# A change to a kernel

A Trainium2 kernel in raw Bass. Each change is traced through the code before it is run; then its result is given, and at the end why.

## The inputs

From the reference program:

~~~python
kernel_name = 'mk_adaln_d1_jaxref_r4_bcd5c7'
~~~

The reference program's inputs, by name, type and shape:

~~~text
L0_attn_x: float32 [16, 1024, 256]
L0_attn_Wq: float32 [256, 256]
L0_attn_Wk: float32 [256, 256]
L0_attn_Wv: float32 [256, 256]
L0_attn_Wo: float32 [256, 256]
L0_attn_b_o: float32 [256]
L0_attn_rel_k_emb: float32 [65, 16]
L0_attn_rel_v_emb: float32 [65, 16]
L0_ffn_w_router: float32 [256]
L0_ffn_W1: float32 [256, 1024]
L0_ffn_b1: float32 [1024]
L0_ffn_W2: float32 [1024, 256]
L0_ffn_b2: float32 [256]
L0_c: float32 [16, 256]
L0_wmod: float32 [256, 1536]
~~~

## The kernel

This version passes the check below. Parts that the changes do not touch are left out, as marked.

~~~python
from contextlib import ExitStack
import concourse.bass as bass
from concourse import mybir
F32 = mybir.dt.float32
BF16 = mybir.dt.bfloat16
ALU = mybir.AluOpType
ACT = mybir.ActivationFunctionType
AX = mybir.AxisListType.X
P = 128
B, S, D = 16, 1024, 256
H, DK = 16, 16
R = 32
NR = 2 * R + 1
KT = D // P
NB = S // P
HB = 4
NG = H // HB
CH = 512
NC = S // CH
XW = P + 2 * R
# ... lines 21 to 27 left out
ROWS = 6 * DK
M_ROWS = ROWS + 2
C_ROWS = ROWS + 5
def scratch(nc):
    def t(name, shape, dt=F32):
        return nc.dram_tensor(name, shape, dt).ap()
    return dict(
        mod_row=t("mod_row", [B, 4 * D]),
        mod_col=t("mod_col", [B, P, 2 * KT]),
# ... lines 37 to 43 stand in the diff
def setup_project(nc, io, dr, w):
    with ExitStack() as ctx:
        def tmp(name, shape, dt=F32):
            return ctx.enter_context(nc.sbuf_tensor(name, shape, dt))
        wnat = tmp("wnat", [P, 3, KT, D])
        cT = tmp("cT", [P, KT, B])
        cth = tmp("cth", [P, KT, B])
        csl = tmp("csl", [P, KT, B])
# ... lines 52 to 65 left out
        dve = ctx.enter_context(nc.semaphore("dve_step"))
# ... lines 67 to 133 left out
        def _(v):
# ... lines 135 to 143 left out
            for n, name in enumerate(("wqT", "wkT")):
                for kt in range(KT):
                    src = pt[n * KT + kt][:, 0:D].rearrange("k (g h d) -> k g d h", g=NG, h=HB)
# ... lines 147 to 175 left out
def project(nc, io, dr, w, nbatch=B):
    with ExitStack() as ctx:
        def sb(name, shape, dt=F32):
            return ctx.enter_context(nc.sbuf_tensor(name, shape, dt))
        def sem(name):
            return ctx.enter_context(nc.semaphore(name))
# ... lines 182 to 188 left out
        nrm = sb("nrm", [P, NB, D])
        hT = sb("hT", [P, 2, KT, S])
        part1 = sb("part1", [P, 2, 5, S], BF16)
# ... lines 192 to 198 stand in the diff
        x_in = [sem(f"x_in{i}") for i in range(2)]
        m_in = [sem(f"m_in{i}") for i in range(2)]
        x_free, m_free = sem("x_free"), sem("m_free")
# ... lines 202 to 204 left out
        part1_ok, rest_ok, rest_free = sem("part1_ok"), sem("rest_ok"), sem("rest_free")
        pool_step, dve_step = sem("pool_step"), sem("dve_step2")
        parts_ok, parts_free = sem("parts_ok"), sem("parts_free")
# ... lines 208 to 214 stand in the diff
        bank = lambda f: ps[f % NP_]
        STORES = 3 * (QK // 2) + 3
        def load(sp, b, p):
            sp.dma_start(xin[:, p], io["x"][bass.ds(b, 1)].rearrange("o (t p) d -> p (o t) d", p=P)).then_inc(x_in[p], 16)
            sp.dma_start(mcol[:, p], dr["mod_col"][bass.ds(b, 1)].rearrange("o p c -> (o p) c")).then_inc(m_in[p], 16)
        @blk.sync
        def _(sp):
            load(sp, 0, 0)
            def step(b, p, last):
# ... lines 224 to 232 left out
                for m in range(QK // 2):
                    sp.wait_ge(parts_ok, 2 * (m + 1))
                    dst = dr["q"] if m < KT else dr["k"]
                    for n, part in enumerate((part1, part2, part3)):
                        to = dst[bass.ds(b * NG + m % KT * 2, 2), n].rearrange("g d (h t) -> g (d h) t", h=HB)
                        sp.dma_start(to, part[:, p, m]).then_inc(parts_out[p], 16)
                sp.wait_ge(parts_ok, QK + NC)
                for n, part in enumerate((part1, part2, part3)):
                    to = dr["c"][bass.ds(b * NG, NG), 2 + n].rearrange("g (h t) -> g h t", h=HB)
                    sp.dma_start(to, part[0:H, p, 4]).then_inc(parts_out[p], 16)
                sp.sem_inc(parts_ok, -(QK + NC))
                for f in range(NB // 2):
# ... lines 245 to 251 stand in the diff
                sp.sem_inc(parts_out[p], 16 * STORES)
            sp.sem_inc(x_free, 1)
            sp.sem_inc(m_free, 1)
# ... lines 255 to 259 left out
            step(nbatch - 1, 1, True)
            for p in range(2):
# ... lines 262 to 270 stand in the diff
                v.wait_ge(x_in[p], 16)
                v.sem_inc(x_in[p], -16)
                for t in range(NB):
                    v.bn_stats(stats[:, t], xin[:, p, t]).then_inc(dve_step, 1)
                v.wait_ge(dve_step, NB)
                for t in range(NB):
                    v.bn_aggr(mv[:, t], stats[:, t]).then_inc(dve_step, 1)
                v.wait_ge(dve_step, 2 * NB)
                v.tensor_scalar(veps[:], mv[:, :, 1], EPS, None, ALU.add).then_inc(var_ok, 1)
                v.wait_ge(rstd_ok, 1)
                v.sem_inc(rstd_ok, -1)
                v.scalar_tensor_tensor(nmr[:], mv[:, :, 0], -1.0, rstd[:], ALU.mult, ALU.mult).then_inc(dve_step, 1)
                v.wait_ge(dve_step, 2 * NB + 1)
# ... lines 284 to 294 left out
            def step(p, last):
                if not last:
                    norm(1 - p, False)
                for f in range(QK + NC):
# ... lines 299 to 303 left out
                    first = part1[0:rows, p, f // 2, col:col + CH]
                    if QK // 2 <= f < QK:
                        v.scalar_tensor_tensor(rest[0:rows, f % 2], bank(f)[0:rows, :], w["rk_col"][:, 0:1], first,
                                               ALU.add, ALU.subtract).then_inc(rest_ok, 1)
                    else:
                        v.tensor_tensor(rest[0:rows, f % 2], bank(f)[0:rows, :], first, ALU.subtract).then_inc(rest_ok, 1)
# ... lines 310 to 312 left out
                for f in range(NB // 2):
                    v.wait_ge(v_full, f + 1)
                    v.wait_ge(v_out[f % 2], 32)
                    v.sem_inc(v_out[f % 2], -32)
# ... lines 317 to 323 stand in the diff
                    v.sem_inc(v_ok, 1)
                v.sem_inc(dve_step, -NB)
# ... lines 326 to 340 left out
            def step(p, last):
                if not last:
                    root()
                for f in range(QK + NC):
                    rows = P if f < QK else H
                    col = f % NC * CH
                    second = part2[0:rows, p, f // 2, col:col + CH]
                    pool.wait_ge(rest_ok, f + 1)
                    pool.sem_inc(ps_free, 1)
                    pool.tensor_copy(second, rest[0:rows, f % 2]).then_inc(pool_step, 1)
                    pool.wait_ge(pool_step, 2 * f + 1)
                    pool.tensor_tensor(part3[0:rows, p, f // 2, col:col + CH], rest[0:rows, f % 2], second,
                                       ALU.subtract).then_inc(pool_step, 1)
                    pool.wait_ge(pool_step, 2 * f + 2)
                    pool.sem_inc(rest_free, 1)
                    pool.sem_inc(parts_ok, 1)
                pool.sem_inc(rest_ok, -(QK + NC))
                pool.sem_inc(pool_step, -2 * (QK + NC))
# ... lines 359 to 366 left out
        def _(act):
            def turn(n, p):
                kt, half = n % KT, n // KT
# ... lines 370 to 384 left out
            def step(p, last):
                act.wait_ge(parts_free, 1)
                act.sem_inc(parts_free, -1)
                if not last:
                    first_use(1 - p)
                for f in range(QK + NC):
                    split(f, p)
                    if f < 2 * KT and not last:
                        turn(f, 1 - p)
                if not last:
                    act.sem_inc(tp_full, -2 * KT)
                act.sem_inc(qkc_full, -(QK + NC))
# ... lines 397 to 407 left out
        def _(pe):
# ... lines 409 to 415 left out
            def fill(f, p):
# ... lines 417 to 429 left out
                for k in range(2):
                    t = 2 * (f - QK - NC) + k
                    for kt in range(KT):
                        mm = pe.matmul(bank(f)[:, k * D:(k + 1) * D], hT[:, p, kt, t * P:(t + 1) * P], w["wvT"][:, kt, :],
# ... lines 434 to 454 left out
            def step(p, last):
                for f in range(FILLS):
                    bank_free(f)
                    fill(f, p)
                    if f < 2 * KT and not last:
                        if f == 0:
                            pe.wait_ge(normed, 1)
                        turn(f)
                if not last:
                    pe.wait_ge(tp_free, 2 * KT)
                    pe.sem_inc(tp_free, -2 * KT)
                    pe.sem_inc(normed, -1)
                    pe.sem_inc(nrm_free, 1)
                    pe.sem_inc(m_free, 1)
# ... lines 469 to 476 left out
XA = XW - R
TA = XA + P - 1
TB = R + P - 1
def window(jb, c):
    lo, hi = max(jb * P - R, c * CH), min(jb * P + P + R, (c + 1) * CH)
    return (lo, hi) if lo < hi else None
def pieces(jb, c):
    lo, hi, at = c * CH, (c + 1) * CH, jb * P
    found = []
    if lo < at:
        found.append((1, lo, min(hi, at)))
# ... lines 488 to 501 stand in the diff
            return ctx.enter_context(nc.sbuf_tensor(name, shape, dt))
        rkT = tmp("rkT", [DK, NR])
        tab = tmp("tab", [DK, TA + TB])
        tp1, tp2, tp3 = (tmp(f"tabp{i}", [DK, TA + TB], BF16) for i in range(3))
# ... lines 506 to 508 left out
        pool_step = ctx.enter_context(nc.semaphore("const_step"))
# ... lines 510 to 533 left out
        def _(v):
# ... lines 535 to 542 left out
            far = rkT[:, NR - 1:NR]
# ... lines 544 to 551 left out
            for r, (lo, hi) in enumerate(((0, XA), (XA, XW))):
                done(v.tensor_tensor(w["rvt"][:, lo:hi], w["rvt"][:, lo:hi],
                                     rvb[:, r].unsqueeze(1).broadcast_to([P, hi - lo, DK]), ALU.subtract))
            done(v.tensor_copy(w["identb"][:], w["ident"][:]))
def attend(nc, dr, w, ngroups=B * NG):
    with ExitStack() as ctx:
        def sb(name, shape, dt=F32):
            return ctx.enter_context(nc.sbuf_tensor(name, shape, dt))
# ... lines 560 to 599 stand in the diff
        def load_qk(sp, g, b3):
            def rows(src, to, lo, parts):
                n = len(parts)
                step = parts[1] - parts[0] if n > 1 else 1
                take = src[bass.ds(g, 1), parts[0]:parts[-1] + 1:step].rearrange("o n d t -> (o n) d t")
                sp.dma_start(to[lo:lo + n * DK, b3], take).then_inc(qk_in[b3], 16)
            rows(dr["q"], qpk, 0, Q_PARTS[0:3])
            rows(dr["q"], qpk, 3 * DK, Q_PARTS[3:5])
            rows(dr["q"], qpk, 5 * DK, Q_PARTS[5:6])
            for n in range(3):
# ... lines 610 to 616 stand in the diff
            sp.sem_inc(m_ok, -1)
# ... lines 618 to 685 stand in the diff
                    lo, hi = (c * CH, min((c + 1) * CH, (ib + 1) * P)) if j == 0 else (max(c * CH, (ib + 1) * P), (c + 1) * CH)
                    rows = (ROWS, C_ROWS)[j]
                    if lo < hi:
                        mms.append((out[:, lo - c * CH:hi - c * CH], qpk[0:rows, b3, at:at + P],
# ... lines 690 to 708 stand in the diff
                    mm = pe.matmul(out[:, lo - c * CH:hi - c * CH], kpk[0:rows, b3, at:at + P],
                                   qpk[0:rows, b3, h * S + lo:h * S + hi], start=(n == 0), stop=True,
                                   skip_group_check=True)
                mm.then_inc(st_win if WIN[t // HB] else st_plain, 1)
            def values(q, b2):
                jb, c = QUADS[q]
# ... lines 715 to 772 stand in the diff
                            pe.wait_ge(dh_ok, DF)
# ... lines 774 to 827 stand in the diff
                    if t % HB == 0 and q >= RING:
                        ring_free(q - RING)
                    if WIN[q]:
                        n_win += 1
                        act.wait_ge(added, n_win)
# ... lines 833 to 888 stand in the diff
                    if WIN[t // HB]:
                        n_win += 1
# ... lines 891 to 956 stand in the diff
        wop = ctx.enter_context(nc.sbuf_tensor("wop", [P, KT, H, 32], F32))
        pt = [ctx.enter_context(nc.psum_tensor(f"wo_t{i}", [P, CH], F32)) for i in range(2)]
        loaded, const_step = ctx.enter_context(nc.semaphore("ffn_in")), ctx.enter_context(nc.semaphore("ffn_const"))
# ... lines 960 to 985 left out
        def _(pe):
            pe.wait_ge(loaded, 16 * (N_WO + 5))
            for hg in range(NG):
                for t in range(KT):
                    mm = pe.transpose(pt[hg // 2][:, hg % 2 * D + t * P:hg % 2 * D + (t + 1) * P],
# ... lines 991 to 1000 left out
def ffn(nc, io, dr, out, w, nbatch=B):
    with ExitStack() as ctx:
        def sb(name, shape, dt=F32):
            return ctx.enter_context(nc.sbuf_tensor(name, shape, dt))
        def sem(name):
            return ctx.enter_context(nc.semaphore(name))
# ... lines 1007 to 1027 left out
        bank = [ctx.enter_context(nc.psum_tensor(f"pf{i}", [P, CH], F32)) for i in range(8)]
# ... lines 1029 to 1044 left out
        var_ok, rstd_ok = sem("var_ok2"), sem("rstd_ok2")
        dve_step, act_step, pool_step = sem("dve_step4"), sem("act_step4"), sem("pool_step4")
# ... lines 1047 to 1068 left out
            def step(b, p, left):
                if left >= 2:
                    sp.wait_ge(x_used, 1)
                    sp.sem_inc(x_used, -1)
                    load(b + 2)
                for f in range(NF):
                    sp.wait_ge(o_ok, f + 1)
                    sp.dma_start(out[bass.ds(b, 1), 2 * f * P:(2 * f + 2) * P].rearrange("o (t p) d -> p (o t) d", p=P),
                                 x1[:, p, 2 * f:2 * f + 2]).then_inc(o_out[p], 16)
                sp.sem_inc(o_ok, -NF)
                if left >= 2:
                    sp.wait_ge(mr_used, 1)
                    sp.sem_inc(mr_used, -1)
                    load_rows(b + 2, p)
# ... lines 1083 to 1141 left out
            def step(b, p, left):
                up()
                pe.wait_ge(sbc_pe, NC)
                pe.sem_inc(sbc_pe, -NC)
                if left >= 1:
                    project()
                down()
                if left >= 1:
                    turn_and_score()
# ... lines 1151 to 1171 left out
            def step(b, p, left):
                for u in range(NU):
                    c, ft = u // FT, u % FT
                    act.wait_ge(up_full, u + 1)
                    act.activation(gT[:, ft, c * CH:(c + 1) * CH], bank[UP + u % 2][:, :], ACT.Gelu_apprx_tanh,
                                   bias=w["b1c"][:, ft:ft + 1]).then_inc(gelu_ok, 1)
                    if u == 3:
                        act.wait_ge(scol_ok, 1)
                        act.sem_inc(scol_ok, -1)
                        act.activation(th[:], scol[:], ACT.Tanh, scale=0.5).then_inc(th_ok, 1)
                act.sem_inc(up_full, -NU)
                if left >= 1:
                    turned()
# ... lines 1185 to 1219 left out
                    go(v.scalar_tensor_tensor(junk[:, lo:hi], sbc[:, lo:hi], s, w["before"][:], ALU.is_equal, ALU.mult,
                                              accum_out=cnt[:, t, 3:4]))
# ... lines 1222 to 1293 left out
            def step(b, p, left):
                ranks()
                if left >= 1:
                    residual_and_norm(1 - p)
                update(p)
                restart()
# ... lines 1300 to 1333 left out
    dr = scratch(nc)
    with ExitStack() as ctx:
        ident = ctx.enter_context(nc.sbuf_tensor("ident", [P, P], F32))
        with ExitStack() as c1:
            def sb(name, shape, dt=F32):
                return c1.enter_context(nc.sbuf_tensor(name, shape, dt))
# ... lines 1340 to 1345 left out
            def sb(name, shape, dt=F32):
                return c2.enter_context(nc.sbuf_tensor(name, shape, dt))
            w = dict(ident=ident, identb=sb("identb", [P, P], BF16), qpk=sb("qpk", [C_ROWS, 3, HB * S], BF16),
                     kpk=sb("kpk", [C_ROWS, 3, HB * S], BF16), rkp=sb("rkp", [ROWS, TA + TB], BF16),
                     rvt=sb("rvt", [P, XW, DK]), spread=sb("spread", [HB, P]))
# ... lines 1351 to 1353 left out
            def sb(name, shape, dt=F32):
                return c3.enter_context(nc.sbuf_tensor(name, shape, dt))
# ... lines 1356 to 1377 left out
~~~

## The check

Each version is built for the chip and then run in the instruction-level simulator with its race detector on. The run must end, and the outputs must be finite and agree with the reference within bounds. A version can fail by a data race, a semaphore race, a deadlock, NaN or inf, wrong values, a read of memory that it has not written, or a refusal by the build. The simulator fills memory that was never written with NaN and refuses most reads of bytes that still belong to an earlier tile.

## Change 1, to the kernel above

~~~diff
--- before.py
+++ after.py
@@ -37,7 +37,7 @@
         q=t("q_parts", [B * NG, 3, DK, HB * S], BF16),
         k=t("k_parts", [B * NG, 3, DK, HB * S], BF16),
         c=t("c_parts", [B * NG, 5, HB * S], BF16),
-        v=t("v_both", [B * NG, NB, P, 2 * HB * 32]),
+        v=t("v_both", [B * NG, NB, P, DK * 2 * HB]),
         ctx=t("ctx", [B * NG, P, S]),
         relv=t("relv_ext", [XW + P, DK]),
     )
@@ -192,7 +192,7 @@
         part2 = sb("part2", [P, 2, 5, S], BF16)
         part3 = sb("part3", [P, 2, 5, S], BF16)
         rest = sb("rest", [P, 2, CH])
-        vout = sb("vout", [P, 2, 2, NG, 2, HB, 32])
+        vout = sb("vout", [P, 2, 2, NG, DK, 2, HB])
         NP_ = 7
         ps = [ctx.enter_context(nc.psum_tensor(f"ps{i}", [P, CH], F32)) for i in range(NP_)]
         tp = ctx.enter_context(nc.psum_tensor("tp", [P, CH], F32))
@@ -208,7 +208,7 @@
         parts_out = [sem(f"parts_out{i}") for i in range(2)]
         v_ok = sem("v_ok")
         v_out = [sem(f"v_out{i}") for i in range(2)]
-        ones_ok, var_ok, rstd_ok = sem("ones_ok"), sem("var_ok"), sem("rstd_ok")
+        var_ok, rstd_ok = sem("var_ok"), sem("rstd_ok")
         blk = ctx.enter_context(nc.Block())
         QK = 8
         FILLS = QK + NC + NB // 2
@@ -245,7 +245,7 @@
                     sp.wait_ge(v_ok, f + 1)
                     for k in range(2):
                         to = dr["v"][bass.ds(b * NG, NG), 2 * f + k].rearrange("g p c -> p g c")
-                        sp.dma_start(to, vout[:, f % 2, k].rearrange("p g r h c -> p g (r h c)")
+                        sp.dma_start(to, vout[:, f % 2, k].rearrange("p g d r h -> p g (d r h)")
                                      ).then_inc(v_out[f % 2], 16)
                 sp.sem_inc(v_ok, -(NB // 2))
             for p in range(2):
@@ -262,9 +262,6 @@
                 sp.wait_ge(parts_out[p], 16 * STORES)
         @blk.vector
         def _(v):
-            for r in range(2):
-                v.memset(vout[:, r, :, :, :, :, DK:32].rearrange("p k g r h c -> p (k g r h) c"), 1.0).then_inc(ones_ok, 1)
-            v.wait_ge(ones_ok, 2)
             for r in range(2):
                 v.sem_inc(v_out[r], 32)
             def norm(p, first):
@@ -317,7 +314,7 @@
                     src = bank(QK + NC + f)[:, :].rearrange("p (g h d) -> p g h d", g=2 * NG, h=HB)
                     for r in range(2):
                         add = w["rv_bc"][:, r].unsqueeze(1).unsqueeze(1).broadcast_to([P, 2 * NG, HB, DK])
-                        to = vout[:, f % 2, :, :, r, :, 0:DK].rearrange("p k g h d -> p (k g) h d")
+                        to = vout[:, f % 2, :, :, :, r].rearrange("p k g d h -> p (k g) h d")
                         v.tensor_tensor(to, src, add, ALU.add).then_inc(dve_step, 1)
                     v.wait_ge(dve_step, 2 * (f + 1))
                     v.sem_inc(ps_v_free, 1)
@@ -488,14 +485,24 @@
     if hi > at:
         found.append((0, max(lo, at), hi))
     return found
-QUADS = [(jb, c) for jb in range(NB) for c in range(NC)]
+NEAR = [(jb, c) for jb in range(NB) for c in range(NC) if window(jb, c)]
+FAR = [(jb, c) for jb in range(NB) for c in range(NC) if not window(jb, c)]
+QUADS = []
+for n, near in enumerate(NEAR):
+    QUADS.append(near)
+    if n % 3 == 0 and len(FAR) > 2:
+        QUADS.append(FAR.pop(0))
+QUADS += FAR
 NQ = len(QUADS)
 WIN = [window(jb, c) is not None for jb, c in QUADS]
+FIRST = [q == min(k for k in range(NQ) if QUADS[k][1] == QUADS[q][1]) for q in range(NQ)]
 NWIN = sum(WIN)
 NT = NQ * HB
 RING = 3
 XF = CH // (HB * NB)
 DF = XW // XF
+JOIN_AT, INVERT_AT, SPREAD_AT = 3, 9, (13, 16)
+TABLE_AT = {19 + f * 43 // DF: f for f in range(DF)}
 def setup_attend(nc, io, dr, w):
     with ExitStack() as ctx:
         def tmp(name, shape, dt=F32):
@@ -560,40 +567,38 @@
         def sem(name):
             return ctx.enter_context(nc.semaphore(name))
         qpk, kpk = w["qpk"], w["kpk"]
-        vs = sb("vs", [P, 2, NB, 2, HB * 32])
-        dt = sb("dt", [P, 2, HB, NB, XW])
-        dh = sb("dh", [P, HB, NB, XW], BF16)
+        vs = sb("vs", [P, 2, NB, DK + 1, 2 * HB])
+        dt = sb("dt", [P, 3, HB, NB, XW])
+        dh = sb("dh", [P, 2, HB, NB, XW], BF16)
         prob = sb("prob", [P, RING * HB, CH])
         tmax = sb("tmax", [P, HB * NB, NC])
         rmax = sb("rmax", [P, HB * NB])
         m1 = sb("m1", [HB * NB, P], BF16)
         m2 = sb("m2", [HB * NB, P], BF16)
         ctxs = sb("ctxs", [P, S])
+        relvs = sb("relvs", [P, R, HB, NB])
         rs = sb("rs", [P, HB * S // P])
         rr = sb("rr", [P, HB * S // P])
         rrow = sb("rrow", [HB, S])
         pp = ctx.enter_context(nc.psum_tensor("pp", [P, 8 * CH], F32))
         bank = lambda n: pp[:, n * CH:(n + 1) * CH]
         ctxT = pp[:, 0:2 * CH]
-        S_BANK, ST_BANK, M_BANK = 2, 4, 7
-        relvT = pp[:, 4 * CH:6 * CH].rearrange("p (a h i) -> p a h i", h=HB, i=NB)
-        bc = pp[:, 6 * CH:8 * CH]
-        D_BANKS = (2, 3, 0, 1)
+        S_BANKS, ST_BANKS, RELV_BANK, SPARE = (2, 3), (6, 4, 5), 4, 7
         qk_in = [sem(f"qk_in{i}") for i in range(3)]
         v_in = [sem(f"v_in{i}") for i in range(2)]
         s_full, s_free = sem("s_full"), sem("s_free")
         st_win, st_plain, added = sem("st_win"), sem("st_plain"), sem("added")
         exp_ok = sem("exp_ok")
         pv_win, pv_plain, win_ok = sem("pv_win"), sem("pv_plain"), sem("win_ok")
-        pwin_ok, ctx_full = sem("pwin_ok"), sem("ctx_full")
-        ctx_pe, ctx_dve, ctx_sp = sem("ctx_pe"), sem("ctx_dve"), sem("ctx_sp")
+        pwin_ok = sem("pwin_ok")
+        ctx_full, ctx_pe, ctx_sp = sem("ctx_full"), sem("ctx_pe"), sem("ctx_sp")
         ctxs_free, ctx_out = sem("ctxs_free"), sem("ctx_out")
         rmax_ok, mT_full, m_ok, m_in = sem("rmax_ok"), sem("mT_full"), sem("m_ok"), sem("m_in")
-        relv_full, relv_free = sem("relv_full"), sem("relv_free")
+        relv_full, relv_free, relvs_ok = sem("relv_full"), sem("relv_free"), sem("relvs_ok")
         rs_in, rr_ok, rrow_in = sem("rs_in"), sem("rr_ok"), sem("rrow_in")
         bc_full, bc_free, ctxn_ok = sem("bc_full"), sem("bc_free"), sem("ctxn_ok")
-        d_full, d_out, dh_ok = sem("d_full"), sem("d_out"), sem("dh_ok")
-        bufs_free = sem("bufs_free")
+        d_full, dh_ok = sem("d_full"), sem("dh_ok")
+        bufs_free, ones_ok = sem("bufs_free"), sem("ones_ok3")
         dve_step, pool_step, act_step = sem("dve_step3"), sem("pool_step3"), sem("act_step3")
         blk = ctx.enter_context(nc.Block())
         N_QK = 7
@@ -610,7 +615,7 @@
                 rows(dr["k"], kpk, 2 * n * DK, K_PARTS[2 * n:2 * n + 2])
             sp.dma_start(qpk[ROWS:C_ROWS, b3], dr["c"][bass.ds(g, 1)].rearrange("o r t -> (o r) t")).then_inc(qk_in[b3], 16)
         def load_v(sp, g, b2):
-            sp.dma_start(vs[:, b2].rearrange("p j r c -> p j (r c)"),
+            sp.dma_start(vs[:, b2, :, 0:DK].rearrange("p j r c -> p j (r c)"),
                          dr["v"][bass.ds(g, 1)].rearrange("o j p c -> p (o j) c")).then_inc(v_in[b2], 16)
         def send_m(sp, b3):
             sp.wait_ge(m_ok, 1)
@@ -618,68 +623,71 @@
             for n, m in enumerate((m1, m2)):
                 sp.dma_start(qpk[ROWS + n:ROWS + n + 1, b3], m[:]).then_inc(m_in, 16)
         def run_steps(eng, step):
+            step(0, 0, True, 3)
             n = (ngroups - 4) // 6 * 6
             if n:
                 with eng.Fori(0, n // 6) as turn:
-                    for i in range(6):
-                        step(turn * 6 + i, i, 3)
-            for g in range(n, ngroups):
-                step(g, g % 6, min(3, ngroups - 1 - g))
+                    for k in range(1, 7):
+                        step(turn * 6 + k, k % 6, False, 3)
+            for g in range(n + 1, ngroups):
+                step(g, g % 6, False, min(3, ngroups - 1 - g))
         @blk.sync
         def _(sp):
             for g in range(3):
                 load_qk(sp, g, g)
             for g in range(2):
                 load_v(sp, g, g)
-            sp.sem_inc(ctx_out, 16)
             send_m(sp, 0)
-            def step(g, i, left):
-                sp.wait_ge(ctx_out, 16)
-                sp.sem_inc(ctx_out, -16)
-                sp.sem_inc(ctxs_free, 1)
-                if left >= 1:
-                    send_m(sp, (i + 1) % 3)
+            def finish(g):
                 sp.wait_ge(ctx_sp, 1)
                 sp.sem_inc(ctx_sp, -1)
                 sp.dma_start(rs[:], ctxs[DK:P:32, :]).then_inc(rs_in, 16)
                 sp.wait_ge(rr_ok, 1)
                 sp.sem_inc(rr_ok, -1)
                 sp.dma_start(rrow[:], rr[:]).then_inc(rrow_in, 16)
+                sp.wait_ge(ctxn_ok, NC)
+                sp.sem_inc(ctxn_ok, -NC)
+                sp.dma_start(dr["ctx"][bass.ds(g, 1)].rearrange("o p t -> (o p) t"), ctxs[:]).then_inc(ctx_out, 16)
+                sp.wait_ge(ctx_out, 16)
+                sp.sem_inc(ctx_out, -16)
+            def step(g, i, first, left):
+                if not first:
+                    finish(g - 1)
+                sp.sem_inc(ctxs_free, 1)
+                if left >= 1:
+                    send_m(sp, (i + 1) % 3)
                 if left >= 2:
                     sp.wait_ge(bufs_free, 1)
                     sp.sem_inc(bufs_free, -1)
                     if left >= 3:
                         load_qk(sp, g + 3, i % 3)
                     load_v(sp, g + 2, i % 2)
-                sp.wait_ge(ctxn_ok, 2)
-                sp.sem_inc(ctxn_ok, -2)
-                sp.dma_start(dr["ctx"][bass.ds(g, 1)].rearrange("o p t -> (o p) t"), ctxs[:]).then_inc(ctx_out, 16)
             run_steps(sp, step)
-            sp.wait_ge(ctx_out, 16)
+            finish(ngroups - 1)
         @blk.tensor
         def _(pe):
-            def tables(b3):
-                pe.wait_ge(qk_in[b3], 16 * N_QK)
-                pe.sem_inc(qk_in[b3], -16 * N_QK)
+            def table(f, b3):
                 q = qpk[0:ROWS, b3].rearrange("r (h j a) -> r a h j", h=HB, a=P)
-                for f in range(DF):
-                    if f >= len(D_BANKS):
-                        pe.wait_ge(dh_ok, f - len(D_BANKS) + 1)
-                    out = bank(D_BANKS[f % len(D_BANKS)]).rearrange("p (x h j) -> p x h j", h=HB, j=NB)
-                    for k in range(XF):
-                        x = f * XF + k
-                        if x < R:
-                            at, a, j0, j1, i0 = TA + R - 1 - x, P - R + x, 1, NB, 0
-                        elif x < R + P:
-                            at, a, j0, j1, i0 = XW - 1 - x, x - R, 0, NB, 0
-                        else:
-                            at, a, j0, j1, i0 = XW - 1 - x, x - R - P, 0, NB - 1, 1
-                        mm = pe.matmul(out[:, k, :, j0:j1], w["rkp"][0:ROWS, at:at + P], q[:, a, :, i0:i0 + j1 - j0],
-                                       start=True, stop=True)
-                    mm.then_inc(d_full, 1)
-            def score_rows(t, b3):
+                if f == 0:
+                    pe.wait_ge(qk_in[b3], 16 * N_QK)
+                    pe.sem_inc(qk_in[b3], -16 * N_QK)
+                else:
+                    pe.wait_ge(dh_ok, f)
+                out = bank(SPARE).rearrange("p (x h j) -> p x h j", h=HB, j=NB)
+                for k in range(XF):
+                    x = f * XF + k
+                    if x < R:
+                        at, a, j0, j1, i0 = TA + R - 1 - x, P - R + x, 1, NB, 0
+                    elif x < R + P:
+                        at, a, j0, j1, i0 = XW - 1 - x, x - R, 0, NB, 0
+                    else:
+                        at, a, j0, j1, i0 = XW - 1 - x, x - R - P, 0, NB - 1, 1
+                    mm = pe.matmul(out[:, k, :, j0:j1], w["rkp"][0:ROWS, at:at + P], q[:, a, :, i0:i0 + j1 - j0],
+                                   start=True, stop=True)
+                mm.then_inc(d_full, 1)
+            def score_rows(t, b3, b2):
                 h, ib, c = t // (NB * NC), t // NC % NB, t % NC
-                out = bank(S_BANK + t % 2)
+                out = bank(S_BANKS[t % 2])
                 at = h * S + ib * P
                 mms = []
                 for j in range(2):
@@ -690,19 +698,19 @@
                                     kpk[0:rows, b3, h * S + lo:h * S + hi]))
                 if ib // 4 == c:
                     o = ib % 4 * P
-                    mms.append((out[:, o:o + P], dh[:, h, ib, R:R + P], w["identb"][:]))
+                    mms.append((out[:, o:o + P], dh[:, b2, h, ib, R:R + P], w["identb"][:]))
                 if ib and (ib - 1) // 4 == c:
                     o = (ib - 1) % 4 * P + P - R
-                    mms.append((out[0:R, o:o + R], dh[:, h, ib - 1, R + P:XW], w["identb"][:, P - R:P]))
+                    mms.append((out[0:R, o:o + R], dh[:, b2, h, ib - 1, R + P:XW], w["identb"][:, P - R:P]))
                 if ib < NB - 1 and (ib + 1) // 4 == c:
                     o = (ib + 1) % 4 * P
-                    mms.append((out[P - R:P, o:o + R], dh[:, h, ib + 1, 0:R], w["identb"][:, 0:R]))
+                    mms.append((out[P - R:P, o:o + R], dh[:, b2, h, ib + 1, 0:R], w["identb"][:, 0:R]))
                 for n, (o, l, r) in enumerate(mms):
                     mm = pe.matmul(o, l, r, start=(n == 0), stop=(n == len(mms) - 1), skip_group_check=True)
                 mm.then_inc(s_full, 1)
             def score_cols(t, b3):
                 (jb, c), h = QUADS[t // HB], t % HB
-                out = bank(ST_BANK + t % 3)
+                out = bank(ST_BANKS[t % 3])
                 at = h * S + jb * P
                 for n, (far, lo, hi) in enumerate(pieces(jb, c)):
                     rows = C_ROWS if far else M_ROWS
@@ -715,58 +723,79 @@
                 found = pieces(jb, c)
                 for n, (far, lo, hi) in enumerate(found):
                     for h in range(HB):
-                        mm = pe.matmul(ctxT[32 * h:32 * h + 32, lo:hi], vs[:, b2, jb, far, 32 * h:32 * h + 32],
+                        mm = pe.matmul(ctxT[32 * h:32 * h + DK + 1, lo:hi], vs[:, b2, jb, :, far * HB + h],
                                        prob[:, q % RING * HB + h, lo - c * CH:hi - c * CH],
-                                       start=(jb == 0), stop=(jb == NB - 1 and n == len(found) - 1),
+                                       start=FIRST[q], stop=False,
                                        skip_group_check=True)
                 mm.then_inc(pv_win if WIN[q] else pv_plain, 1)
-            def relative_values(b2):
-                win = dt[:, b2]
-                for a in range(R):
+            def relative_values(lo, hi, b3):
+                win = dt[:, b3]
+                half = R // 2
+                for a in range(lo, hi):
+                    out = bank(RELV_BANK + a // half).rearrange("p (a h i) -> p a h i", h=HB, i=NB)[:, a % half]
                     for q in range(4):
                         x = R * q + a + R
-                        mm = pe.matmul(relvT[32 * q:32 * q + DK, a], w["rvt"][:, XW - 1 - x], win[:, :, :, x],
-                                       start=True, stop=(0 < q < 3), skip_group_check=True)
+                        pe.matmul(out[32 * q:32 * q + DK], w["rvt"][:, XW - 1 - x], win[:, :, :, x],
+                                  start=True, stop=(0 < q < 3), skip_group_check=True)
                     x = R + P + a
-                    pe.matmul(relvT[0:DK, a, :, 1:NB], w["rvt"][:, XW - 1 - x], win[:, :, 0:NB - 1, x],
+                    pe.matmul(out[0:DK, :, 1:NB], w["rvt"][:, XW - 1 - x], win[:, :, 0:NB - 1, x],
                               start=False, stop=True, skip_group_check=True)
-                    mm = pe.matmul(relvT[96:96 + DK, a, :, 0:NB - 1], w["rvt"][:, XW - 1 - a], win[:, :, 1:NB, a],
+                    mm = pe.matmul(out[96:96 + DK, :, 0:NB - 1], w["rvt"][:, XW - 1 - a], win[:, :, 1:NB, a],
                                    start=False, stop=True, skip_group_check=True)
-                mm.then_inc(relv_full, 1)
+                    if a % half == half - 1:
+                        mm.then_inc(relv_full, 1)
             def turn_max():
                 pe.wait_ge(rmax_ok, 1)
                 pe.sem_inc(rmax_ok, -1)
-                pe.transpose(bank(M_BANK)[0:HB * NB, 0:P], rmax[:], w["ident"][:]).then_inc(mT_full, 1)
-            def spread():
-                pe.wait_ge(rrow_in, 16)
-                pe.sem_inc(rrow_in, -16)
-                for c in range(NC):
-                    pe.matmul(bc[:, c * CH:(c + 1) * CH], w["spread"][:], rrow[:, c * CH:(c + 1) * CH],
-                              start=True, stop=True).then_inc(bc_full, 1)
-            tables(0)
+                pe.transpose(bank(SPARE)[0:HB * NB, 0:P], rmax[:], w["ident"][:]).then_inc(mT_full, 1)
+            def join():
+                pe.wait_ge(relvs_ok, 1)
+                pe.sem_inc(relvs_ok, -1)
+                for q in range(4):
+                    for c in range(NC):
+                        for h in range(HB):
+                            to = ctxT[32 * h:32 * h + DK, c * CH:(c + 1) * CH].rearrange("p (i a) -> p i a", a=P)
+                            mm = pe.matmul(to[:, :, R * q:R * q + R], w["ident"][:, 32 * q:32 * q + DK],
+                                           relvs[:, :, h, c * NB // 2:(c + 1) * NB // 2].rearrange("p a i -> p i a"),
+                                           start=False, stop=True, skip_group_check=True)
+                mm.then_inc(ctx_full, 1)
+            def spread(c):
+                if c == 0:
+                    pe.wait_ge(rrow_in, 16)
+                    pe.sem_inc(rrow_in, -16)
+                else:
+                    pe.wait_ge(bc_free, c)
+                pe.matmul(bank(SPARE), w["spread"][:], rrow[:, c * CH:(c + 1) * CH],
+                          start=True, stop=True).then_inc(bc_full, 1)
+            def spread_taken():
+                pe.wait_ge(bc_free, NC)
+                pe.sem_inc(bc_free, -NC)
+            for f in range(DF):
+                table(f, 0)
             pe.wait_ge(dh_ok, DF)
             pe.sem_inc(dh_ok, -DF)
             for t in range(NT):
                 if t >= 2:
                     pe.wait_ge(s_free, t - 1)
-                score_rows(t, 0)
+                score_rows(t, 0, 0)
             pe.wait_ge(s_free, NT)
             pe.sem_inc(s_free, -NT)
             turn_max()
-            tables(1)
-            pe.sem_inc(relv_free, 1)
-            pe.sem_inc(bc_free, 1)
-            def step(g, i, left):
+            pe.wait_ge(m_in, 32)
+            for f in range(DF):
+                table(f, 1)
+            pe.wait_ge(ones_ok, 2)
+            pe.sem_inc(relv_free, 2)
+            pe.sem_inc(ctx_pe, 1)
+            def step(g, i, first, left):
                 b3, n3, b2 = i % 3, (i + 1) % 3, i % 2
                 pe.wait_ge(m_in, 32)
                 pe.sem_inc(m_in, -32)
-                pe.wait_ge(relv_free, 1)
-                pe.sem_inc(relv_free, -1)
-                pe.wait_ge(bc_free, 1)
-                pe.sem_inc(bc_free, -1)
                 for t in range(NT):
                     if t >= 3:
                         pe.wait_ge(exp_ok, t - 2)
+                    elif t >= 1:
+                        pe.wait_ge(relv_free, t)
                     score_cols(t, b3)
                     if left >= 1:
                         if t == 0:
@@ -774,54 +803,74 @@
                             pe.sem_inc(dh_ok, -DF)
                         if t >= 2:
                             pe.wait_ge(s_free, t - 1)
-                        score_rows(t, n3)
+                        score_rows(t, n3, 1 - b2)
                     if t % HB == HB - 1 and t > HB:
                         if t // HB == 1:
+                            pe.sem_inc(relv_free, -2)
                             pe.wait_ge(v_in[b2], 16)
                             pe.sem_inc(v_in[b2], -16)
+                            pe.wait_ge(ctx_pe, 1)
+                            pe.sem_inc(ctx_pe, -1)
                         values(t // HB - 1, b2)
+                    if t == JOIN_AT and not first:
+                        join()
+                    if t in SPREAD_AT and not first:
+                        spread(SPREAD_AT.index(t))
+                    if t in TABLE_AT and left >= 2:
+                        if TABLE_AT[t] == 0 and not first:
+                            spread_taken()
+                        table(TABLE_AT[t], (i + 2) % 3)
                 pe.wait_ge(exp_ok, NT)
                 pe.sem_inc(exp_ok, -NT)
                 values(NQ - 1, b2)
+                pe.wait_ge(pwin_ok, 1)
+                pe.sem_inc(pwin_ok, -1)
+                relative_values(0, R // 4, b3)
+                if left >= 2:
+                    pe.wait_ge(dh_ok, DF)
+                else:
+                    spread_taken()
                 if left >= 1:
                     pe.wait_ge(s_free, NT)
                     pe.sem_inc(s_free, -NT)
                     turn_max()
-                pe.wait_ge(pwin_ok, 1)
-                pe.sem_inc(pwin_ok, -1)
-                relative_values(b2)
-                pe.wait_ge(ctx_pe, 1)
-                pe.sem_inc(ctx_pe, -1)
-                if left >= 2:
-                    tables((i + 2) % 3)
-                spread()
+                relative_values(R // 4, R, b3)
             run_steps(pe, step)
+            join()
+            for c in range(NC):
+                spread(c)
         @blk.scalar
         def _(act):
-            def tables_out(b2):
-                for f in range(DF):
-                    act.wait_ge(d_full, f + 1)
-                    x0 = f * XF
-                    j0 = 1 if x0 < R else 0
-                    j1 = NB - 1 if x0 >= R + P else NB
-                    src = bank(D_BANKS[f % len(D_BANKS)]).rearrange("p (x h j) -> p h j x", h=HB, j=NB)
-                    act.activation(dt[:, b2, :, j0:j1, x0:x0 + XF], src[:, :, j0:j1, :], ACT.Copy).then_inc(d_out, 1)
-                act.sem_inc(d_full, -DF)
+            def table_out(f, b3, b2):
+                act.wait_ge(d_full, f + 1)
+                x0 = f * XF
+                j0 = 1 if x0 < R else 0
+                j1 = NB - 1 if x0 >= R + P else NB
+                src = bank(SPARE).rearrange("p (x h j) -> p h j x", h=HB, j=NB)
+                act.activation(dt[:, b3, :, j0:j1, x0:x0 + XF], src[:, :, j0:j1, :], ACT.Copy)
+                act.activation(dh[:, b2, :, j0:j1, x0:x0 + XF], src[:, :, j0:j1, :], ACT.Copy).then_inc(dh_ok, 1)
+                if f == DF - 1:
+                    act.sem_inc(d_full, -DF)
             def ring_free(q):
                 n = sum(WIN[:q + 1])
                 if WIN[q]:
                     act.wait_ge(win_ok, n)
                 else:
                     act.wait_ge(pv_plain, q + 1 - n)
-            tables_out(0)
-            tables_out(1)
-            act.sem_inc(win_ok, NWIN)
-            act.sem_inc(pv_plain, NQ - NWIN)
-            def step(g, i, left):
-                act.wait_ge(win_ok, NWIN)
-                act.wait_ge(pv_plain, NQ - NWIN)
-                act.sem_inc(win_ok, -NWIN)
-                act.sem_inc(pv_plain, -(NQ - NWIN))
+            for b3 in range(2):
+                for f in range(DF):
+                    table_out(f, b3, b3)
+            def context_out():
+                act.wait_ge(ctx_full, 1)
+                act.sem_inc(ctx_full, -1)
+                act.wait_ge(ctxs_free, 1)
+                act.sem_inc(ctxs_free, -1)
+                act.activation(ctxs[:], ctxT, ACT.Copy).then_inc(act_step, 1)
+                act.wait_ge(act_step, 1)
+                act.sem_inc(act_step, -1)
+                act.sem_inc(ctx_pe, 1)
+                act.sem_inc(ctx_sp, 1)
+            def step(g, i, first, left):
                 n_win = n_plain = 0
                 for t in range(NT):
                     q = t // HB
@@ -833,56 +882,67 @@
                     else:
                         n_plain += 1
                         act.wait_ge(st_plain, n_plain)
-                    act.activation(prob[:, q % RING * HB + t % HB], bank(ST_BANK + t % 3), ACT.Exp,
+                    act.activation(prob[:, q % RING * HB + t % HB], bank(ST_BANKS[t % 3]), ACT.Exp,
                                    scale=SCALE).then_inc(exp_ok, 1)
+                    if t in TABLE_AT and left >= 2:
+                        table_out(TABLE_AT[t], (i + 2) % 3, i % 2)
+                    if t == JOIN_AT and not first:
+                        context_out()
                 act.sem_inc(added, -n_win)
                 act.sem_inc(st_plain, -n_plain)
-                act.wait_ge(ctx_full, 1)
-                act.sem_inc(ctx_full, -1)
-                act.wait_ge(ctxs_free, 1)
-                act.sem_inc(ctxs_free, -1)
-                act.activation(ctxs[:], ctxT, ACT.Copy).then_inc(act_step, 1)
-                act.wait_ge(act_step, 1)
-                act.sem_inc(act_step, -1)
-                for s in (ctx_pe, ctx_dve, ctx_sp):
-                    act.sem_inc(s, 1)
+                act.wait_ge(win_ok, NWIN)
+                act.wait_ge(pv_plain, NQ - NWIN)
+                act.sem_inc(win_ok, -NWIN)
+                act.sem_inc(pv_plain, -(NQ - NWIN))
                 if left >= 2:
-                    tables_out(i % 2)
                     act.sem_inc(bufs_free, 1)
+                half = R // 2
+                for k in range(2):
+                    act.wait_ge(relv_full, k + 1)
+                    act.activation(relvs[:, k * half:(k + 1) * half].rearrange("p a h i -> p (a h i)"),
+                                   bank(RELV_BANK + k), ACT.Copy).then_inc(act_step, 1)
+                    act.wait_ge(act_step, k + 1)
+                    act.sem_inc(relv_free, 1)
+                act.sem_inc(relvs_ok, 1)
+                act.sem_inc(relv_full, -2)
+                act.sem_inc(act_step, -2)
             run_steps(act, step)
+            context_out()
         @blk.vector
         def _(v):
-            def round_table(f, b2):
-                v.wait_ge(d_out, f + 1)
-                x0 = f * XF
-                j0 = 1 if x0 < R else 0
-                j1 = NB - 1 if x0 >= R + P else NB
-                v.tensor_copy(dh[:, :, j0:j1, x0:x0 + XF], dt[:, b2, :, j0:j1, x0:x0 + XF]).then_inc(dh_ok, 1)
             def tile_max(t):
                 v.wait_ge(s_full, t + 1)
-                v.tensor_reduce(tmax[:, t // NC, t % NC:t % NC + 1], bank(S_BANK + t % 2), AX, ALU.max).then_inc(s_free, 1)
+                v.tensor_reduce(tmax[:, t // NC, t % NC:t % NC + 1], bank(S_BANKS[t % 2]), AX, ALU.max).then_inc(s_free, 1)
             def row_max():
                 v.sem_inc(s_full, -NT)
                 v.drain()
                 v.tensor_reduce(rmax[:], tmax[:], AX, ALU.max).then_inc(rmax_ok, 1)
                 v.wait_ge(mT_full, 1)
                 v.sem_inc(mT_full, -1)
-                src = bank(M_BANK)[0:HB * NB, 0:P]
+                src = bank(SPARE)[0:HB * NB, 0:P]
                 v.tensor_scalar(m1[:], src, -1.0, None, ALU.mult).then_inc(dve_step, 1)
                 v.wait_ge(dve_step, 1)
                 v.sem_inc(dve_step, -1)
                 v.scalar_tensor_tensor(m2[:], src, -1.0, m1[:], ALU.mult, ALU.subtract).then_inc(m_ok, 1)
-            for f in range(DF):
-                round_table(f, 0)
-            v.sem_inc(d_out, -DF)
+            def invert():
+                v.wait_ge(rs_in, 16)
+                v.sem_inc(rs_in, -16)
+                v.reciprocal(rr[:], rs[:]).then_inc(rr_ok, 1)
+            def normalise(c):
+                v.wait_ge(bc_full, 1)
+                v.sem_inc(bc_full, -1)
+                v.tensor_tensor(ctxs[:, c * CH:(c + 1) * CH], bank(SPARE), ctxs[:, c * CH:(c + 1) * CH],
+                                ALU.mult).then_inc(dve_step, 1)
+                v.wait_ge(dve_step, 1)
+                v.sem_inc(dve_step, -1)
+                v.sem_inc(bc_free, 1)
+                v.sem_inc(ctxn_ok, 1)
+            v.memset(vs[:, :, :, DK], 1.0).then_inc(ones_ok, 1)
+            v.memset(ctxT, 0.0).then_inc(ones_ok, 1)
             for t in range(NT):
                 tile_max(t)
             row_max()
-            for f in range(DF):
-                round_table(f, 1)
-            v.sem_inc(d_out, -DF)
-            def step(g, i, left):
-                b2 = i % 2
+            def step(g, i, first, left):
                 n_win = 0
                 for t in range(NT):
                     (jb, c), h = QUADS[t // HB], t % HB
@@ -891,66 +951,42 @@
                         v.wait_ge(st_win, n_win)
                         lo, hi = window(jb, c)
                         x0 = lo - jb * P + R
-                        cols = bank(ST_BANK + t % 3)[:, lo - c * CH:hi - c * CH]
-                        v.tensor_tensor(cols, cols, dt[:, b2, h, jb, x0:x0 + hi - lo], ALU.add).then_inc(added, 1)
+                        cols = bank(ST_BANKS[t % 3])[:, lo - c * CH:hi - c * CH]
+                        v.tensor_tensor(cols, cols, dt[:, i % 3, h, jb, x0:x0 + hi - lo], ALU.add).then_inc(added, 1)
                     if left >= 1:
                         tile_max(t)
+                    if t == INVERT_AT and not first:
+                        invert()
+                    if t - 1 in SPREAD_AT and not first:
+                        normalise(SPREAD_AT.index(t - 1))
                 v.sem_inc(st_win, -n_win)
                 if left >= 1:
                     row_max()
-                v.wait_ge(rs_in, 16)
-                v.sem_inc(rs_in, -16)
-                v.reciprocal(rr[:], rs[:]).then_inc(rr_ok, 1)
-                v.wait_ge(relv_full, 1)
-                v.sem_inc(relv_full, -1)
-                v.wait_ge(ctx_dve, 1)
-                v.sem_inc(ctx_dve, -1)
-                for n in range(4 * HB):
-                    if left >= 2 and n < DF:
-                        round_table(n, b2)
-                    h, q = n // 4, n % 4
-                    to = ctxs[32 * h:32 * h + DK].rearrange("p (i a) -> p i a", a=P)[:, :, R * q:R * q + R]
-                    part = relvT[32 * q:32 * q + DK, :, h, :].rearrange("p a i -> p i a")
-                    v.tensor_tensor(to, part, to, ALU.add).then_inc(dve_step, 1)
-                if left >= 2:
-                    v.sem_inc(d_out, -DF)
-                v.wait_ge(dve_step, 4 * HB)
-                v.sem_inc(dve_step, -4 * HB)
-                v.sem_inc(relv_free, 1)
-                for c in range(NC):
-                    v.wait_ge(bc_full, c + 1)
-                    v.tensor_tensor(ctxs[:, c * CH:(c + 1) * CH], bc[:, c * CH:(c + 1) * CH],
-                                    ctxs[:, c * CH:(c + 1) * CH], ALU.mult).then_inc(dve_step, 1)
-                v.sem_inc(bc_full, -NC)
-                v.wait_ge(dve_step, NC)
-                v.sem_inc(dve_step, -NC)
-                v.sem_inc(bc_free, 1)
-                v.sem_inc(ctxn_ok, 2)
             run_steps(v, step)
+            invert()
+            for c in range(NC):
+                normalise(c)
         @blk.gpsimd
         def _(pool):
-            def step(g, i, left):
-                n = 0
-                for q, (jb, c) in enumerate(QUADS):
-                    if not WIN[q]:
-                        continue
-                    n += 1
-                    pool.wait_ge(pv_win, n)
-                    if q == NQ - 1:
-                        pool.sem_inc(ctx_full, 1)
-                    lo, hi = window(jb, c)
-                    x0, s0 = lo - jb * P + R, q % RING * HB
-                    copy = pool.tensor_copy(dt[:, i % 2, :, jb, x0:x0 + hi - lo],
-                                            prob[:, s0:s0 + HB, lo - c * CH:hi - c * CH])
-                    if q < NQ - 1:
-                        copy.then_inc(win_ok, 1)
-                    else:
-                        copy.then_inc(pool_step, 1)
-                        pool.wait_ge(pool_step, 1)
-                        pool.sem_inc(pool_step, -1)
-                        pool.sem_inc(win_ok, 1)
-                        pool.sem_inc(pwin_ok, 1)
-                pool.sem_inc(pv_win, -NWIN)
+            def copy_window(q, b3):
+                jb, c = QUADS[q]
+                n = sum(WIN[:q + 1])
+                pool.wait_ge(pv_win, n)
+                lo, hi = window(jb, c)
+                x0, s0 = lo - jb * P + R, q % RING * HB
+                pool.tensor_copy(dt[:, b3, :, jb, x0:x0 + hi - lo],
+                                 prob[:, s0:s0 + HB, lo - c * CH:hi - c * CH]).then_inc(pool_step, 1)
+                pool.wait_ge(pool_step, n)
+                pool.sem_inc(win_ok, 1)
+                if n == NWIN:
+                    pool.sem_inc(pwin_ok, 1)
+                    pool.sem_inc(pv_win, -NWIN)
+                    pool.sem_inc(pool_step, -NWIN)
+            def step(g, i, first, left):
+                for t in range(NT):
+                    q = t // HB - 1
+                    if t % HB == HB - 1 and q >= 0 and WIN[q]:
+                        copy_window(q, i % 3)
             run_steps(pool, step)
 def setup_ffn(nc, io, w):
     with ExitStack() as ctx:
~~~

### Trace

1. Hunks in order.
- Scratch `v`: the row shrinks to `DK * 2 * HB` = 128.
- `vout`: becomes `[P,2,2,NG,DK,2,HB]`. The ones memset and `ones_ok` go; the store and the DVE destination are re-indexed.
- `QUADS`: reordered, with new `FIRST`, `JOIN_AT`, `TABLE_AT` and `SPREAD_AT`.
- Attend buffers: `vs` 17 by 8, `dt` three deep, `dh` two deep, new `relvs`. Banks: ctxT 0-1, S 2-3, ST 6,4,5, relv 4-5, spare 7.
- SP: `finish(g-1)` moves into the next step.
- PE: single `table(f)` calls, `join`, `spread(c)`, `values` with M=17.
- ACT: writes `dt`, `dh`, `relvs`, `ctxs`.
- DVE: memsets, `invert`, `normalise`. Pool: `copy_window`.

2. Does the V layout agree end to end? `vout[:, f % 2, :, :, :, r]` is p,k,g,d,h, and k and g merge since k's stride is NG times g's. The source has 512 = 8·4·16 elements, read as (g,h,d), and the destination is permuted to h,d. The store flattens (d r h) to 128. The load fills `vs[:, b2, :, 0:DK]`, 16·8 = 128 contiguous elements per j. `values` takes column `far * HB + h` with stride 8, which is r·4+h. It agrees. Row 16 comes from `v.memset(vs[:, :, :, DK], 1.0)`, bytes no load covers, and PE passes `wait_ge(ones_ok, 2)` before any values.

3. The new quad order by hand: (0,0),(0,1),(1,0),(2,0),(3,0),(1,1),(3,1),(4,0),(4,1),(2,1),(5,1),(6,1),(7,1),(5,0),(6,0),(7,0). That is 16 quads, 10 with windows. `FIRST` is true at q=0 (c=0) and q=1 (c=1). Both have jb=0, hence one piece covering all 512 columns. Each h lies in its own quadrant, so `start` clears only its own bank × quadrant, as the Trainium skill's PSUM page defines the zero region. Later pieces accumulate. `stop=False` is harmless: that page says `last_mm` has no effect, and `score_rows` already leaves partial regions unstopped under `skip_group_check`.

4. Are ctxT rows 17..31 of each quadrant ever unwritten when ACT copies all 128 partitions? `v.memset(ctxT, 0.0)` fills them, and tables no longer use banks 0-1. Row 16 holds the sums, as `ctxs[DK:P:32, :]` expects.

5. `relvs` copies all rows of banks 4-5, though relative values fill only 32q..32q+15. The others hold scores from ST tiles, whose pieces cover all 512 columns and 128 rows; they are finite. Join's stationary `ident[:, 32q:32q+16]` multiplies them by zero. Destination [16,4,32] matches moving (i,a) [128,4,32], with `c*NB//2` = 0 or 4. The bits on rows 0..15 are set, so `start=False` adds. Within relv, each corner matmul follows its own quadrant's start for the same a, so its bits are set.

6. Bank 4-5 turnover. Relv writes follow `exp_ok` = 64. Tile 63 uses bank 6, and so does tile 0 of the next step, covered by the same wait. Tile 1 (bank 4) waits `relv_free` 1 and tile 2 (bank 5) waits 2; ACT raises each after its `act_step` wait. PE takes 2 back at t=7, and ACT's next raises follow `relv_full` at the step end. Step 0 uses the preamble's +2.

7. Bank 7 users, one after another.
- Preamble: tables 0, `turn_max`, then `wait_ge(m_in, 32)`, which implies DVE's reads ended, then tables 1.
- Step g: `dh_ok` ≥ 12 at t=0, spread(0) at t=13, spread(1) at 16 after `bc_free` 1, `spread_taken` and table 0 at 19.
- Tables fall at 19,22,26,29,33,36,40,44,47,51,54,58, each after the preceding `dh_ok`. Then `dh_ok` 12 precedes `turn_max`.
- With left=1 or 0, `spread_taken` stands at the end. The next step opens on `m_in`.
- Last: after step 63 clears `bc_free`, spread(1) waits for 1 afresh.
All closed by waits.

8. The first ACT copy in `table_out` has no increment. ScalarE is strict FIFO per the Trainium skill's PSUM page, and the `dh` copy behind it raises `dh_ok`. DVE reads `dt` after PE consumed that count and raised `st_win`. For reuse of `dt[(i+2)%3]`, group g-1's readers: DVE through `added`, Pool through `win_ok` 10, PE through `d_full`. `dh[i%2]` was last read by score_rows(g) in step g-1, before the same `d_full`.

9. Deadlock, middle step. ACT t=3 waits `ctx_full`; PE joins at t=3 after `relvs_ok` from the former step. `ctxs_free` was raised by SP in the former step. SP then moves `rs`; DVE at t=9 inverts; `rrow` arrives for PE at 13. DVE has by then s_full up to 14. At t=14 DVE runs tile_max(14) before normalise(0), so PE at 16 has its `s_free` 15. PE then waits `bc_free` 1, raised from that normalise. DVE 17 takes spread(1), with tile 17's inputs supplied by PE before t=19. ACT's end waits need values(15) and Pool's copy of q=12, neither of which waits on ACT's relv part. `turn_max` needs `rmax_ok`, which needs only DVE's loop. No cycle.

10. Ring and values: at t=7 `exp_ok` ≥ 5 covers exps 0..3. ACT at q=3 needs `win_ok` 1; Pool gets pv_win 1 at t=7. Plain counts at q=1,5,9,13,14,15 give 6. ctxT reuse: values(0) at t=7 waits `ctx_pe`.

11. Semaphore clears. `relv_full`, `pv_win`, `d_full` and `added` are taken down by the engine that waits on them, after the full count was awaited; new increments follow those waits through PE. `bc_full` falls before `bc_free` rises. The unconsumed `m_in` wait in the preamble sees the same 32 as step 0's; the next DMAs need step 0's `m_ok`.

12. Loads: `bufs_free` follows `pv_plain` 6, hence values(15), so both `vs[b2]` and `qpk[i%3]` are finished. Steps 0, 1..60, 61..63 carry left 3, 3, 2/1/0, matching loads up to 63.

13. SBUF: dt 73728, dh 24576, vs 8704, relvs 4096, prob 24576, ctxs 4096, rrow 4096, small ones 1152: 145024. Weights: qpk and kpk 49152, rvt 12288, rkp 896, spread 512, ident 512, identb 256: 63616. Sum 208640 against about 212,800, about 4,200 bytes spare. Lines 1351-1353 are left out.

14. Weighing: no fault was found. The riskiest new access is PE rewriting banks 4-5 while ACT drains relv, closed by `pe.wait_ge(relv_free, t)`. Remaining doubt lies in the space margin with unseen lines and in the ACT copy without its own increment. The forecast is that the version passes.

Verdict before the run: it passes the check (chance of passing: 83 in 100).

### Result

The version passed the check.

## Why change 1 passed

A near version failed with a data race:

~~~text
RaceCondition: Serialization hazard (Pool instruction with Q7 core 0 reading SBUF partitions 32-47 then Pool instruction with Q7 core 2 reading SBUF partitions 32-47): the earlier instruction is Pool instruction #377 and engine Pool is only synchronized with Pool instructions through #363 when the current instruction issues; two Q7 cores both reading, or both writing, the same 16 SBUF partitions at the same time can corrupt data and hang the Pool engine (seen on trn2 hardware). Make the Pool engine wait for the earlier instruction's completion before it issues the current one.
Earlier instruction:
[cut]
~~~

From that version to this one (the hunks that bear on the fault; 12 others are left out):

~~~diff
--- before.py
+++ after.py
@@ -752,4 +749,15 @@
                 pe.sem_inc(rmax_ok, -1)
                 pe.transpose(bank(SPARE)[0:HB * NB, 0:P], rmax[:], w["ident"][:]).then_inc(mT_full, 1)
+            def join():
+                pe.wait_ge(relvs_ok, 1)
+                pe.sem_inc(relvs_ok, -1)
+                for q in range(4):
+                    for c in range(NC):
+                        for h in range(HB):
+                            to = ctxT[32 * h:32 * h + DK, c * CH:(c + 1) * CH].rearrange("p (i a) -> p i a", a=P)
+                            mm = pe.matmul(to[:, :, R * q:R * q + R], w["ident"][:, 32 * q:32 * q + DK],
+                                           relvs[:, :, h, c * NB // 2:(c + 1) * NB // 2].rearrange("p a i -> p i a"),
+                                           start=False, stop=True, skip_group_check=True)
+                mm.then_inc(ctx_full, 1)
             def spread(c):
                 if c == 0:
@@ -805,4 +813,6 @@
                             pe.sem_inc(ctx_pe, -1)
                         values(t // HB - 1, b2)
+                    if t == JOIN_AT and not first:
+                        join()
                     if t in SPREAD_AT and not first:
                         spread(SPREAD_AT.index(t))
@@ -827,4 +837,5 @@
                 relative_values(R // 4, R, b3)
             run_steps(pe, step)
+            join()
             for c in range(NC):
                 spread(c)
@@ -937,38 +956,17 @@
                     if left >= 1:
                         tile_max(t)
-                    if not first:
-                        if t - 1 == SPREAD_AT[0]:
-                            v.wait_ge(relv_in, 1)
-                            v.sem_inc(relv_in, -1)
-                        if t - 1 in SPREAD_AT:
-                            normalise(SPREAD_AT.index(t - 1))
+                    if t == INVERT_AT and not first:
+                        invert()
+                    if t - 1 in SPREAD_AT and not first:
+                        normalise(SPREAD_AT.index(t - 1))
                 v.sem_inc(st_win, -n_win)
                 if left >= 1:
                     row_max()
-                v.wait_ge(rs_in, 16)
-                v.sem_inc(rs_in, -16)
-                v.reciprocal(rr[:], rs[:]).then_inc(rr_ok, 1)
             run_steps(v, step)
-            v.wait_ge(relv_in, 1)
+            invert()
             for c in range(NC):
                 normalise(c)
         @blk.gpsimd
         def _(pool):
-            def place_relv(n):
-                h, q = n // 4, n % 4
-                if n == 0:
-                    pool.wait_ge(relvs_ok, 1)
-                    pool.sem_inc(relvs_ok, -1)
-                to = relvc[32 * h:32 * h + DK].rearrange("p (i a) -> p i a", a=P)[:, :, R * q:R * q + R]
-                pool.tensor_copy(to, relvs[32 * q:32 * q + DK, :, h, :].rearrange("p a i -> p i a")).then_inc(add_step, 1)
-            def add_relv():
-                pool.wait_ge(add_step, 4 * HB)
-                pool.sem_inc(relvs_free, 1)
-                pool.wait_ge(ctx_pool, 1)
-                pool.sem_inc(ctx_pool, -1)
-                pool.tensor_tensor(ctxs[:], ctxs[:], relvc[:], ALU.add).then_inc(add_step, 1)
-                pool.wait_ge(add_step, 4 * HB + 1)
-                pool.sem_inc(add_step, -(4 * HB + 1))
-                pool.sem_inc(relv_in, 1)
             def copy_window(q, b3):
                 jb, c = QUADS[q]
@@ -987,19 +985,8 @@
             def step(g, i, first, left):
                 for t in range(NT):
-                    if not first and t < 2 * HB:
-                        for k in range(2):
-                            place_relv(2 * t + k)
-                    if not first and t == 2 * HB:
-                        add_relv()
                     q = t // HB - 1
                     if t % HB == HB - 1 and q >= 0 and WIN[q]:
                         copy_window(q, i % 3)
-            pool.memset(relvc[:], 0.0).then_inc(pool_step, 1)
-            pool.wait_ge(pool_step, 1)
-            pool.sem_inc(pool_step, -1)
             run_steps(pool, step)
-            for n in range(4 * HB):
-                place_relv(n)
-            add_relv()
 def setup_ffn(nc, io, w):
     with ExitStack() as ctx:
~~~

The place most likely to break was putting the relative-value sums, held at partitions 32q to 32q+15, under the context rows at 32h. The near version did it on Pool: `place_relv` copied `relvs[32 * q:32 * q + DK, ...]` with only an increment of `add_step`, awaited later in `add_relv`. At q = 1 the operand starts at partition 32, so core 0 reads 32-47. A copy over all 128 partitions starts at 0, so core 2 reads those same partitions. The message supplies the rule: Pool must wait for the first before issuing the second. The pair is likely `place_relv(13)` at t = 6 and `copy_window(0, ...)` at t = 7. The message gives only ids, and `add_relv` itself waits for `add_step` 16.

The passing version has no such copy. `join()` moves the blocks on TensorE through `w["ident"][:, 32 * q:32 * q + DK]` with `start=False`. The has_written bits on rows 0-15 were set by `values`, so each product adds, as the PSUM page of the Trainium skill states. Pool's only compute in `attend` is `copy_window`, on 128 partitions from 0, so each core keeps its own 16; `pool.wait_ge(pool_step, n)` also orders each copy before the next. The kernel before the change likewise had only full-height Pool copies there, and did the partition-shifting adds on DVE.

The trace in hindsight. The forecast was right. Steps 3 to 6 decided it: first quads, zeroed context rows, the join and the handover of banks 4-5. No conclusion is false, but step 8 misnames Pool as a reader of `dt`: `copy_window` reads `prob` and writes `dt`, and `win_ok` 10 orders those writes. The recount agrees: 16 quads with 10 windows, the table times 19 to 58, 208640 bytes with about 4,200 spare. The trace never asked which Q7 core touches which partitions, the hazard that sank the near version; step 10 treats Pool only as a supplier of counts. Step 8 rests on strict FIFO: both copies are ScalarE compute, so the later copy's increment also covers the unmarked `dt` write ahead of it. The simulator accepted it; on a chip it is not run. Step 13 left lines 1351-1353 unseen; the pass settles that space suffices.

To carry over. When small copies between partition ranges are moved to or from Pool, compare the start partition of each Pool operand with those of later Pool instructions, and require a completion wait where two different cores reach the same 16 partitions.
